# A change to a kernel

A Trainium2 kernel in raw Bass. Each change is traced through the code before it is run; then its result is given, and at the end why.

## The inputs

The reference program's inputs, by name, type and shape:

~~~text
L0_attn_x: float32 [4, 2048, 512]
L0_attn_mu_r: float32 [512]
L0_attn_mu_k: float32 [512]
L0_attn_mu_v: float32 [512]
L0_attn_wkv_w: float32 [512]
L0_attn_wkv_u: float32 [512]
L0_attn_Wr: float32 [512, 512]
L0_attn_Wk: float32 [512, 512]
L0_attn_Wv: float32 [512, 512]
L0_attn_Wo: float32 [512, 512]
L0_ffn_W1: float32 [2048, 512]
L0_ffn_W2: float32 [512, 2048]
L0_ffn_W3: float32 [2048, 512]
~~~

## The kernel

This version passes the check below. Parts that the changes do not touch are left out, as marked.

~~~python
from contextlib import ExitStack
import concourse.bass as bass
import numpy as np
from concourse import mybir
B, T, C, H = 4, 2048, 512, 2048
P = 128
N = 512
CHUNKS = B * T // N
CHUNKS_PER_ROW = T // N
KT = C // P
TT = N // P
FT = H // P
EPS = 1e-5
START = -1e38
LAG = 2
RING = 4
RAW = 4
MIX_AHEAD = 3
HID_SLOTS = 3
FLIP_AT = 12
def unit_order():
    order = [(q, kt) for q in ("k", "v", "r") for kt in range(KT)]
    for j in range(FT):
        order += [("w1", j), ("w3", j)]
        if j >= LAG:
            order.append(("w2", j - LAG))
        c, behind = divmod(j - 5, 4)
        if behind == 0 and c >= 0:
            order.append(("wo", c))
    return order + [("w2", FT - 2), ("wo", KT - 1), ("w2", FT - 1)]
UNITS = unit_order()
UNIT_AT = {u: n for n, u in enumerate(UNITS)}
NU = len(UNITS)
PLAIN = [u for u in UNITS if u[0] != "w2"]
PLAIN_AT = {u: m for m, u in enumerate(PLAIN)}
RESIDENT = PLAIN[1::4]
RESIDENT_AT = {u: n for n, u in enumerate(RESIDENT)}
EARLY = 5
STREAMED = [u for u in UNITS if u not in RESIDENT_AT]
STREAMED_AT = {u: n for n, u in enumerate(STREAMED)}
TURNS = len(STREAMED) // RING
assert len(STREAMED) % RING == 0
POOL_COLUMNS, DVE_COLUMNS = slice(0, 224), slice(224, C)
def split_in_step(j):
    return [m for m, u in enumerate(PLAIN) if m >= 14 and (
        u[1] == j + 1 if u[0] != "wo" else (4 * u[1] + 5 if u[1] < KT - 1 else FT) == j + 1)]
def w2_split_in_step(j):
    return range(FT * j // 3, FT * (j + 1) // 3) if j < 3 else ()
def of_slot(units, slot):
    return [u for u in units if u in STREAMED_AT and STREAMED_AT[u] % RING == slot]
def build(nc, x, w_units, vectors, hadamard, identity, out):
    f32, f32r = mybir.dt.float32, mybir.dt.float32r
    ALU, ACT = mybir.AluOpType, mybir.ActivationFunctionType
    split = nc.dram_tensor("split_units", [NU, P, 2 * C], f32, kind="Internal").ap()
# ... lines 55 to 57 left out
    with ctx:
        def sb(name, shape, dt=f32, stack=ctx):
            return stack.enter_context(nc.sbuf_tensor(name, shape, dt))
        def sem(name):
            return ctx.enter_context(nc.semaphore(name))
        ident = sb("ident", [P, P])
        had = sb("had", [P, P])
        vec = sb("vec", [P, 5, KT])
# ... lines 66 to 78 left out
        banks = [ctx.enter_context(nc.psum_tensor(f"bank{i}", [P, N], f32)) for i in range(4)]
        acc = [ctx.enter_context(nc.psum_tensor(f"acc{i}", [P, C], f32)) for i in range(TT)]
        xn = sb("xn", [P, TT, C])
        xt = sb("xt", [P, KT, N + 1])
        xs = sb("xs", [P, 2, KT, N], f32r)
        mixf = [sb(f"mixf{i}", [P, N]) for i in range(MIX_AHEAD)]
        mix = [sb(f"mix{i}", [P, 2, N], f32r) for i in range(MIX_AHEAD)]
        kvr = sb("kvr", [P, 3, KT, N])
        hidf = [sb(f"hidf{i}", [P, N]) for i in range(HID_SLOTS)]
        hid = [sb(f"hid{i}", [P, 2, N], f32r) for i in range(HID_SLOTS)]
        raw = [sb(f"raw{i}", [P, C]) for i in range(RAW)]
        ring = [sb(f"ring{i}", [P, 2, C], f32r) for i in range(RING)]
        resident = [sb(f"resident{i}", [P, 2, C], f32r) for i in range(EARLY)]
        with ExitStack() as early:
            fly = [sb(f"fly{i}", [P, FT, C], f32, early) for i in range(2)]
        att = [sb(f"att{i}", [P, 2, N], f32r) for i in range(2)]
        tmp = [sb(f"tmp{i}", [P, N]) for i in range(7)]
        pab = sb("pab", [P, 3, N + 1])
        res = sb("res", [P, TT, C])
        resident += [sb(f"resident{i}", [P, 2, C], f32r) for i in range(EARLY, len(RESIDENT))]
        per = {}
        def counted(name, n):
            s = sem(name)
            per[s.name] = n
            return s
        const_loaded = sem("const_loaded")
        const_made = sem("const_made")
        decay_made = sem("decay_made")
        w2_loaded = [sem(f"w2_loaded{i}") for i in range(4)]
        raw_loaded = [sem(f"raw_loaded{i}") for i in range(RAW)]
        w2_stored = [sem(f"w2_stored{i}") for i in range(2)]
        unit_stored = [sem(f"unit_stored{i}") for i in range(RING)]
        x_loaded = counted("x_loaded", 16)
        res_loaded = counted("res_loaded", 16)
        out_stored = counted("out_stored", 16)
        slot_loaded = [counted(f"slot_loaded{i}", 16 * TURNS) for i in range(RING)]
        w2_psum = sem("w2_psum")
        w2_copied = sem("w2_copied")
        fly_dve = sem("fly_dve")
        fly_pool = sem("fly_pool")
        w2_hi, w2_lo = sem("w2_hi"), sem("w2_lo")
        unit_hi, unit_lo = sem("unit_hi"), sem("unit_lo")
        unit_done = counted("unit_done", NU)
        rkv_bank = counted("rkv_bank", 9)
        xt_psum = counted("xt_psum", KT)
# ... lines 124 to 147 left out
        def wait(eng, s, t, k):
            value = t * per[s.name] + k
            if not isinstance(value, int) or value > 0:
                eng.wait_ge(s, value)
        def wait_unit(eng, t, unit):
            wait(eng, unit_done, t, UNIT_AT[unit] + 1)
        def wait_item(eng, t, n):
            wait(eng, unit_done, t, n + 1 if n >= 0 else n + 13 - NU)
        block = ctx.enter_context(nc.Block())
        def over_chunks(eng, chunk):
            chunk(0)
            with eng.Fori(1, CHUNKS - 1) as t:
                chunk(t)
            chunk(CHUNKS - 1)
        def is_last(t):
            return isinstance(t, int) and t == CHUNKS - 1
        @block.sync
        def _(sp):
            def rows(a, t):
                return a[bass.ds(t * N, N), :].rearrange("(t p) c -> p t c", p=P)
            def load_x(t):
                wait(sp, xt_psum, t - 1, KT)
                sp.dma_start(xn[:, :, :], rows(x, t)).then_inc(x_loaded, 16)
            def load_residual(t):
                if isinstance(t, int) and t == 0:
                    sp.wait_ge(w2_lo, FT)
                wait(sp, out_stored, t - 1, 16)
                sp.dma_start(res[:, :, :], rows(x, t)).then_inc(res_loaded, 16)
            def store(t):
                wait(sp, out_ready, t, TT)
                sp.dma_start(rows(out, t), res[:, :, :]).then_inc(out_stored, 16)
            def load_unit(t, unit):
                n = STREAMED_AT[unit]
                wait(sp, unit_done, t, UNIT_AT[STREAMED[n - RING]] + 1 - (NU if n < RING else 0))
                sp.dma_start(ring[n % RING][:, :, :].bitcast(f32),
                             split[UNIT_AT[unit]].rearrange("p (a c) -> p a c", a=2))\
                    .then_inc(slot_loaded[n % RING], 16)
            def load_raw(m):
                if m >= RAW:
                    sp.wait_ge(unit_lo, m + 1 - RAW)
                name, i = PLAIN[m]
                sp.dma_start(raw[m % RAW][:, :], w_units[name][i]).then_inc(raw_loaded[m % RAW], 16)
            def store_w2(j):
                sp.wait_ge(w2_lo, j + 1)
                sp.dma_start(split[UNIT_AT["w2", j]].rearrange("p (a c) -> p a c", a=2),
                             att[j % 2][:, :, :].bitcast(f32)).then_inc(w2_stored[j % 2], 16)
            def first_chunk():
                for n, unit in enumerate(UNITS):
                    if unit[0] == "w1":
                        for j in w2_split_in_step(unit[1]):
                            store_w2(j)
                    if unit[0] == "w2":
                        i, j = STREAMED_AT[unit], unit[1]
                        sp.wait_ge(w2_stored[j % 2], 16 * (j // 2 + 1))
                        stored = of_slot([u for u in PLAIN if UNIT_AT[u] < n], i % RING)
                        sp.wait_ge(unit_stored[i % RING], 16 * len(stored))
                        load_unit(0, unit)
                        continue
                    m = PLAIN_AT[unit]
                    sp.wait_ge(unit_lo, m + 1)
                    if unit in STREAMED_AT:
                        sp.dma_start(split[n].rearrange("p (a c) -> p a c", a=2),
                                     ring[STREAMED_AT[unit] % RING][:, :, :].bitcast(f32))\
                            .then_inc(unit_stored[STREAMED_AT[unit] % RING], 16)
                    if m + RAW < len(PLAIN):
                        load_raw(m + RAW)
                    if unit == ("w1", 1):
                        load_x(1)
                    if unit == ("w1", 6):
                        load_residual(0)
            def chunk(t):
                for n, unit in enumerate(STREAMED):
                    load_unit(t, unit)
                    if n == 4 and not is_last(t):
                        load_x(t + 1)
                    if n == 9:
                        store(t - 1)
                    if n == 20:
                        load_residual(t)
            sp.dma_start(xn[:, :, :], rows(x, 0)).then_inc(x_loaded, 16)
            sp.dma_start(ident[:, :], identity).then_inc(const_loaded, 16)
            sp.dma_start(vec[:, :, :], vectors).then_inc(const_loaded, 16)
            for m in range(RAW):
                load_raw(m)
            sp.dma_start(had[:, :], hadamard).then_inc(const_loaded, 16)
            for i in range(4):
                sp.dma_start(fly[0][:, 4 * i:4 * i + 4, :],
                             w_units["w2"][4 * i:4 * i + 4].rearrange("j p c -> p j c")).then_inc(w2_loaded[i], 16)
            first_chunk()
            for i in range(RING):
                sp.wait_ge(unit_stored[i], 16 * len(of_slot(PLAIN, i)))
            with sp.Fori(1, CHUNKS - 1) as t:
                chunk(t)
            chunk(CHUNKS - 1)
            store(CHUNKS - 1)
            wait(sp, out_stored, CHUNKS - 1, 16)
        def butterflies(eng, done, half_stage, cols):
            stage, difference = divmod(half_stage, 2)
            h = 2 ** stage
            view = "p (g two h) c -> p g two h c"
            src, dst = (fly[(stage + i) % 2][:, :, :].rearrange(view, two=2, h=h) for i in (1, 0))
            if not stage:
                eng.wait_ge(w2_copied, FT)
            elif not difference:
                eng.wait_ge(done, 2 * stage)
            for g in range(FT // (2 * h)):
                last = eng.tensor_tensor(dst[:, g, difference, :, cols], src[:, g, 0, :, cols],
                                         src[:, g, 1, :, cols], ALU.subtract if difference else ALU.add)
            last.then_inc(done, 1)
        @block.gpsimd
        def _(pool):
            def inverse_root(t):
                wait(pool, var_ready, t, 1)
                pool.tensor_tensor(rstd[:, :], var_eps[:, :], half[:, :], ALU.pow).then_inc(rstd_ready, 1)
            pool.wait_ge(const_made, 1)
            inverse_root(0)
            for i in range(8):
                butterflies(pool, fly_pool, i, POOL_COLUMNS)
            inverse_root(1)
            with pool.Fori(2, CHUNKS) as t:
                inverse_root(t)
        @block.tensor
        def _(pe):
            def weights(t, unit):
                first = isinstance(t, int) and t == 0
                if first and unit in PLAIN_AT:
                    pe.wait_ge(unit_lo, PLAIN_AT[unit] + 1)
                if unit in RESIDENT_AT:
                    return resident[RESIDENT_AT[unit]]
                n = STREAMED_AT[unit]
                w2 = of_slot([("w2", j) for j in range(FT)], n % RING)
                if first and unit in w2:
                    pe.wait_ge(slot_loaded[n % RING], 16 * (w2.index(unit) + 1))
                elif not first:
                    wait(pe, slot_loaded[n % RING], t, 16 * (n // RING + 1 + len(w2) - TURNS))
                return ring[n % RING]
            def transposes(t, kts, into):
                wait(pe, xn_ready, t, TT)
                for kt in kts:
                    for tt in range(TT):
                        last = pe.transpose(banks[into + kt % 2][:, tt * P:(tt + 1) * P],
                                            xn[:, tt, kt * P:(kt + 1) * P], ident[:, :])
                    last.then_inc(xt_psum, 1)
# ... lines 291 to 345 left out
            def ffn_down(t, j):
                wait(pe, hid_hi, t, j + 1)
                wait(pe, hid_lo, t, j + 1)
                down(t, ("w2", j), hid[j % HID_SLOTS], first=j == 0, final=j == FT - 1)
            def att_down(t, c):
                wait(pe, att_hi, t, c + 1)
                wait(pe, att_lo, t, c + 1)
                down(t, ("wo", c), att[c % 2])
            def chunk(t):
                for n in range(12):
                    rkv_item(t, n)
                for j in range(FT):
                    up(t, j)
                    if j in (FLIP_AT, FLIP_AT + 1) and not is_last(t):
                        wait(pe, hid_full, t, j)
                        transposes(t + 1, (0, 1) if j == FLIP_AT else (2, 3), 2 - 2 * (j % 2))
                    if j >= LAG:
                        ffn_down(t, j - LAG)
                    if j >= 5 and j % 4 == 1:
                        att_down(t, (j - 5) // 4)
                ffn_down(t, FT - 2)
                att_down(t, KT - 1)
                ffn_down(t, FT - 1)
            pe.wait_ge(const_loaded, 48)
            transposes(0, (0, 1), 2)
            transposes(0, (2, 3), 0)
            for j in range(FT):
                pe.wait_ge(w2_loaded[j // 4], 16)
                if j >= TT:
                    pe.wait_ge(w2_copied, j + 1 - TT)
                pe.matmul(acc[j % TT][:, :], had[:, :], fly[0][:, j, :], start=True, stop=True).then_inc(w2_psum, 1)
            over_chunks(pe, chunk)
        @block.scalar
        def _(act):
            def mix_first(t, n):
                q, kt = divmod(n, KT)
                if n == 0:
                    wait(act, xt_copied, t, KT)
                    wait(act, shift_ready, t, 1)
                wait(act, mix_lo, t, n + 1 - MIX_AHEAD)
                act.activation(mixf[n % MIX_AHEAD][:, :], xt[:, kt, 0:N], ACT.Copy,
                               scale=one_less_mu[:, q, kt:kt + 1]).then_inc(mix_prev, 1)
            def mix_second(t, n):
                wait(act, mix_full, t, n + 1)
                wait_item(act, t, n - MIX_AHEAD)
                act.activation(mix[n % MIX_AHEAD][:, 0, :], mixf[n % MIX_AHEAD][:, :],
                               ACT.Copy).then_inc(mix_hi, 1)
            def evacuate(t, q):
                for m in range(KT):
                    if m < KT - 1:
                        wait(act, rkv_bank, t, 3 * q + m + 1)
                    else:
                        wait_item(act, t, 4 * q + 3)
                    if q == 0 and m == 0:
                        wait(act, att_full, t - 1, KT)
                    act.activation(kvr[:, q, m, :], banks[m][:, :], ACT.Tanh if q == 2 else ACT.Copy,
                                   scale=0.5 if q == 2 else 1.0).then_inc(kvr_ready, 1)
            def copy_xt(t, kts, bank):
                wait(act, shift_ready, t, 1)
                for kt in kts:
                    wait(act, xt_psum, t, kt + 1)
                    act.activation(xt[:, kt, 1:N + 1], banks[bank + kt % 2][:, :],
                                   ACT.Copy).then_inc(xt_copied, 1)
            def split_hi(m):
                unit = PLAIN[m]
                act.wait_ge(raw_loaded[m % RAW], 16 * (m // RAW + 1))
                if unit in RESIDENT_AT:
                    dst = resident[RESIDENT_AT[unit]]
                    if RESIDENT_AT[unit] == EARLY:
                        act.wait_ge(w2_lo, FT)
                else:
                    n = STREAMED_AT[unit]
                    dst = ring[n % RING]
                    if n >= RING:
                        act.wait_ge(unit_done, UNIT_AT[STREAMED[n - RING]] + 1)
                        stored = of_slot([u for u in PLAIN[:m]], n % RING)
                        act.wait_ge(unit_stored[n % RING], 16 * len(stored))
                act.activation(dst[:, 0, :], raw[m % RAW][:, :], ACT.Copy,
                               scale=0.5 if unit[0] == "wo" else 1.0).then_inc(unit_hi, 1)
            def split_w2_hi(j):
                if j == 0:
                    act.wait_ge(fly_dve, 8)
                    act.wait_ge(fly_pool, 8)
                if j >= 2:
                    act.wait_ge(w2_stored[j % 2], 16 * (j // 2))
                act.activation(att[j % 2][:, 0, :], fly[1][:, j, :], ACT.Copy).then_inc(w2_hi, 1)
            def exponentials(t, c):
                for i, a in enumerate((0, 1, 4, 5)):
                    wait(act, exp_arg, t, 4 * c + i + 1)
                    act.activation(tmp[a][:, :], tmp[a][:, :], ACT.Exp).then_inc(wkv_exp, 1)
            def chunk(t):
                first = isinstance(t, int) and t == 0
                wait(act, unit_done, t, UNIT_AT[("w3", FT - 1)] + 1 - NU)
                for kt in range(KT):
                    act.activation(xs[:, 0, kt, :], xt[:, kt, 1:N + 1], ACT.Copy).then_inc(xs_hi, 1)
                mix_first(t, MIX_AHEAD)
                for n in range(12):
                    if n % KT == KT - 1:
                        evacuate(t, n // KT)
                    if n + MIX_AHEAD < 12:
                        mix_second(t, n + MIX_AHEAD)
                    if n + MIX_AHEAD + 1 < 12:
                        mix_first(t, n + MIX_AHEAD + 1)
                    if first and n + RAW < 14:
                        split_hi(n + RAW)
                exponentials(t, 0)
                for j in range(FT):
                    f = hidf[j % HID_SLOTS]
                    wait_unit(act, t, ("w1", j))
                    wait(act, hid_lo, t, j + 1 - HID_SLOTS)
                    act.activation(f[:, :], banks[2 * (j % 2)][:, :], ACT.Tanh, scale=0.5)\
                        .then_inc(gate_tanh, 1)
                    if j in (FLIP_AT, FLIP_AT + 1) and not is_last(t):
                        copy_xt(t + 1, (0, 1) if j == FLIP_AT else (2, 3), 2 - 2 * (j % 2))
                    wait(act, hid_full, t, j + 1)
                    wait(act, unit_done, t, UNIT_AT[("w2", (j - HID_SLOTS) % FT)] + 1
                         - (NU if j < HID_SLOTS else 0))
                    act.activation(hid[j % HID_SLOTS][:, 0, :], f[:, :], ACT.Copy).then_inc(hid_hi, 1)
                    if first:
                        for m in split_in_step(j):
                            split_hi(m)
                        for i in w2_split_in_step(j):
                            split_w2_hi(i)
                    c, stage = divmod(j + 1, 4)
                    if stage == 0 and c < KT:
                        exponentials(t, c)
                    if stage == 3:
                        wait(act, att_full, t, c + 1)
                        if first and c < 2:
                            act.wait_ge(w2_stored[c], 8 * FT)
                        wait(act, unit_done, t, UNIT_AT[("wo", (c - 2) % KT)] + 1 - (NU if c < 2 else 0))
                        act.activation(att[c % 2][:, 0, :], tmp[6][:, :], ACT.Copy).then_inc(att_hi, 1)
                if not is_last(t):
                    mix_first(t + 1, 0)
                    for n in range(MIX_AHEAD):
                        if n + 1 < MIX_AHEAD:
                            mix_first(t + 1, n + 1)
                        mix_second(t + 1, n)
            act.wait_ge(const_loaded, 48)
            act.activation(exp_w[:, :], vec[:, 3, :], ACT.Exp).then_inc(decay_made, 1)
            act.wait_ge(decay_made, 1)
            act.activation(decay[:, :], exp_w[:, :], ACT.Copy, scale=-1.0).then_inc(decay_made, 1)
            for m in range(2):
                split_hi(m)
            act.wait_ge(const_made, 2)
            copy_xt(0, (0, 1), 2)
            copy_xt(0, (2, 3), 0)
            mix_first(0, 0)
            for n in range(MIX_AHEAD):
                if n + 1 < MIX_AHEAD:
                    mix_first(0, n + 1)
                mix_second(0, n)
            for m in range(2, RAW):
                split_hi(m)
            for j in range(FT):
                act.wait_ge(w2_psum, j + 1)
                act.activation(fly[1][:, j, :], acc[j % TT][:, :], ACT.Copy,
                               scale=0.5 / float(np.sqrt(H))).then_inc(w2_copied, 1)
            over_chunks(act, chunk)
        @block.vector
        def _(dve):
            steps = [0, 0]
            def step(ins):
                steps[0] += 1
                ins.then_inc(vec_step, 1)
                return steps[0]
            def wait_step(base, k):
                dve.wait_ge(vec_step, base + k)
            def token_stats(t, tt):
                if tt == 0:
                    wait(dve, x_loaded, t, 16)
                return step(dve.bn_stats(stats[:, tt, :], xn[:, tt, :]))
            def token_mean_var(tt):
                return step(dve.bn_aggr(mean_var[:, tt, :], stats[:, tt, :]))
            def add_eps(base, ready):
                wait_step(base, ready)
                dve.tensor_scalar(var_eps[:, :], mean_var[:, :, 1], EPS, None, ALU.add).then_inc(var_ready, 1)
            def normalise(t, tt):
                wait(dve, rstd_ready, t, 1)
                dve.tensor_scalar(xn[:, tt, :], xn[:, tt, :], mean_var[:, tt, 0:1], rstd[:, tt:tt + 1],
                                  ALU.subtract, ALU.mult).then_inc(xn_ready, 1)
            def mix_item(t, n):
                q, kt = divmod(n, KT)
                f = mixf[n % MIX_AHEAD]
                wait(dve, mix_prev, t, n + 1)
                dve.scalar_tensor_tensor(f[:, :], xt[:, kt, 1:N + 1], vec[:, q, kt:kt + 1], f[:, :],
                                         ALU.mult, ALU.add).then_inc(mix_full, 1)
            def mix_rest(t, n):
                f, m = mixf[n % MIX_AHEAD], mix[n % MIX_AHEAD]
                wait(dve, mix_hi, t, n + 1)
                dve.tensor_tensor(m[:, 1, :], f[:, :], m[:, 0, :].bitcast(f32), ALU.subtract)\
                    .then_inc(mix_lo, 1)
            def mix_items(t, first, end):
                mix_item(t, first)
                for n in range(first + 1, end):
                    mix_item(t, n)
                    mix_rest(t, n - 1)
                mix_rest(t, end - 1)
            def shift(t):
                dve.tensor_scalar(xt[:, :, 0:1], xt[:, :, N:N + 1],
                                  keep[:, bass.ds(t, 1)], None, ALU.mult).then_inc(shift_ready, 1)
            def wkv(t, base, c, stage, at):
# ... lines 548 to 583 left out
                else:
# ... lines 585 to 594 left out
                    dve.scalar_tensor_tensor(tmp[6][:, :], th, 1.0, tmp[6][:, :], ALU.add,
                                             ALU.mult).then_inc(att_full, 1)
            def att_rest(t, c):
                wait(dve, att_hi, t, c + 1)
                dve.tensor_tensor(att[c % 2][:, 1, :], tmp[6][:, :], att[c % 2][:, 0, :].bitcast(f32),
                                  ALU.subtract).then_inc(att_lo, 1)
            def split_lo(m):
                unit = PLAIN[m]
                dst = resident[RESIDENT_AT[unit]] if unit in RESIDENT_AT else ring[STREAMED_AT[unit] % RING]
                dve.wait_ge(unit_hi, m + 1)
                dve.scalar_tensor_tensor(dst[:, 1, :], raw[m % RAW][:, :], 0.5 if unit[0] == "wo" else 1.0,
                                         dst[:, 0, :].bitcast(f32), ALU.mult, ALU.subtract).then_inc(unit_lo, 1)
            def split_w2_lo(j):
                dve.wait_ge(w2_hi, j + 1)
                dve.tensor_tensor(att[j % 2][:, 1, :], fly[1][:, j, :], att[j % 2][:, 0, :].bitcast(f32),
                                  ALU.subtract).then_inc(w2_lo, 1)
            def chunk(t):
                steps[0] = 0
                first = isinstance(t, int) and t == 0
# ... lines 614 to 618 left out
                for n in range(MIX_AHEAD, 12):
# ... lines 620 to 622 left out
                    if n == 7:
                        for kt in range(KT):
                            wait(dve, xs_hi, t, kt + 1)
                            dve.tensor_tensor(xs[:, 1, kt, :], xt[:, kt, 1:N + 1],
                                              xs[:, 0, kt, :].bitcast(f32), ALU.subtract).then_inc(xs_lo, 1)
                    if first:
                        split_lo(n + RAW - MIX_AHEAD)
                        if n >= 4:
                            butterflies(dve, fly_dve, n - 4, DVE_COLUMNS)
                if first:
                    split_lo(13)
                    dve.wait_ge(fly_pool, 8)
                    dve.wait_ge(fly_dve, 8)
                wkv(t, base, 0, 0, at)
                for j in range(FT):
                    f, h, b = hidf[j % HID_SLOTS], hid[j % HID_SLOTS], 2 * (j % 2)
                    wait(dve, gate_tanh, t, j + 1)
                    g = step(dve.scalar_tensor_tensor(f[:, :], f[:, :], 1.0, banks[b][:, :], ALU.add, ALU.mult))
                    wait_unit(dve, t, ("w3", j))
                    wait_step(base, g)
                    dve.tensor_tensor(f[:, :], f[:, :], banks[b + 1][:, :], ALU.mult).then_inc(hid_full, 1)
                    if first:
                        for m in split_in_step(j):
                            split_lo(m)
                        for i in w2_split_in_step(j):
                            split_w2_lo(i)
                    c, stage = divmod(j + 1, 4)
                    if stage == 0:
                        att_rest(t, c - 1)
# ... lines 652 to 685 left out
            step(dve.memset(keep3[:, :].rearrange("p (s a) -> p s a", a=3)[:, 0:CHUNKS + 1:rows, :], 0.0))
            step(dve.memset(reset3[:, :].rearrange("p (s a) -> p s a", a=3)[:, 0:CHUNKS + 1:rows, 0], START))
            step(dve.memset(carry[:, :, 0], START))
            dve.wait_ge(const_loaded, 48)
            dve.tensor_scalar(one_less_mu[:, :, :], vec[:, 0:3, :], -1.0, 1.0, ALU.mult, ALU.add)\
                .then_inc(const_made, 1)
            dve.wait_ge(decay_made, 2)
            for tt in range(TT):
                wait_step(0, token_stats(0, tt))
                done = token_mean_var(tt)
            add_eps(0, done)
            for tt in range(TT):
                normalise(0, tt)
            dve.memset(xt[:, :, 0], 0.0).then_inc(shift_ready, 1)
            steps[1] = steps[0]
            for m in range(2):
                split_lo(m)
            mix_items(0, 0, MIX_AHEAD)
            for m in range(2, RAW):
                split_lo(m)
            over_chunks(dve, chunk)
STEPS = 15 * KT + FT + 2 * TT
def _square_units(w):
    return np.ascontiguousarray(w.T).reshape(KT, P, C)
def _up_units(w):
    return np.ascontiguousarray(w.reshape(FT, P, KT, P).transpose(0, 3, 2, 1)).reshape(FT, P, KT * P)
def kernel(L0_attn_x, L0_attn_mu_r, L0_attn_mu_k, L0_attn_mu_v, L0_attn_wkv_w, L0_attn_wkv_u,
# ... lines 713 to 721 left out
    vectors = np.stack([np.asarray(v).reshape(KT, P).T for v in
                        (L0_attn_mu_k, L0_attn_mu_v, L0_attn_mu_r, L0_attn_wkv_w, L0_attn_wkv_u)], axis=1)
    hadamard = np.ones((1, 1), np.float32)
    while len(hadamard) < P:
        hadamard = np.block([[hadamard, hadamard], [hadamard, -hadamard]])
# ... lines 727 to 733 left out
    ap = {n: nc.dram_tensor(n, a.shape, mybir.dt.from_np(a.dtype), kind="ExternalInput").ap()
          for n, a in arrays.items()}
    out = nc.dram_tensor("out", (B * T, C), mybir.dt.float32, kind="ExternalOutput").ap()
# ... lines 737 to 741 left out
~~~

## The check

Each version is built for the chip and then run in the instruction-level simulator with its race detector on. The run must end, and the outputs must be finite and agree with the reference within bounds. A version can fail by a data race, a semaphore race, a deadlock, NaN or inf, wrong values, a read of memory that it has not written, or a refusal by the build. The simulator fills memory that was never written with NaN and refuses most reads of bytes that still belong to an earlier tile.

## Change 1, to the kernel above

~~~diff
--- before.py
+++ after.py
@@ -31,23 +31,27 @@
 UNITS = unit_order()
 UNIT_AT = {u: n for n, u in enumerate(UNITS)}
 NU = len(UNITS)
-PLAIN = [u for u in UNITS if u[0] != "w2"]
-PLAIN_AT = {u: m for m, u in enumerate(PLAIN)}
-RESIDENT = PLAIN[1::4]
+RESIDENT = [u for u in UNITS if u[0] != "w2"][1::4]
 RESIDENT_AT = {u: n for n, u in enumerate(RESIDENT)}
-EARLY = 5
+EARLY = RESIDENT[:4]
 STREAMED = [u for u in UNITS if u not in RESIDENT_AT]
 STREAMED_AT = {u: n for n, u in enumerate(STREAMED)}
 TURNS = len(STREAMED) // RING
 assert len(STREAMED) % RING == 0
-POOL_COLUMNS, DVE_COLUMNS = slice(0, 224), slice(224, C)
+SPLIT_AHEAD = 4
+BY_POOL = [u for u in UNITS[12:] if u[0] in ("w2", "w3")]
+BY_DVE = [u for u in UNITS if u not in BY_POOL]
+RAW_ORDER = [u for u in UNITS if u[0] != "w2"]
+STORED = [u for u in UNITS if u not in EARLY]
+POOL_COLUMNS, DVE_COLUMNS = slice(0, 304), slice(304, C)
+def in_slot(units, slot):
+    return [u for u in units if u not in EARLY and UNIT_AT[u] % RING == slot]
 def split_in_step(j):
-    return [m for m, u in enumerate(PLAIN) if m >= 14 and (
-        u[1] == j + 1 if u[0] != "wo" else (4 * u[1] + 5 if u[1] < KT - 1 else FT) == j + 1)]
-def w2_split_in_step(j):
-    return range(FT * j // 3, FT * (j + 1) // 3) if j < 3 else ()
-def of_slot(units, slot):
-    return [u for u in units if u in STREAMED_AT and STREAMED_AT[u] % RING == slot]
+    return [u for u in units_of_step(j + 1) if UNIT_AT[u] >= 14]
+def units_of_step(j):
+    return [u for u in UNITS[12:] if (
+        j == (u[1] if u[0] in ("w1", "w3") else min(u[1] + LAG, FT) if u[0] == "w2"
+              else min(4 * u[1] + 5, FT)))]
 def build(nc, x, w_units, vectors, hadamard, identity, out):
     f32, f32r = mybir.dt.float32, mybir.dt.float32r
     ALU, ACT = mybir.AluOpType, mybir.ActivationFunctionType
@@ -84,29 +88,33 @@
         mixf = [sb(f"mixf{i}", [P, N]) for i in range(MIX_AHEAD)]
         mix = [sb(f"mix{i}", [P, 2, N], f32r) for i in range(MIX_AHEAD)]
         kvr = sb("kvr", [P, 3, KT, N])
-        hidf = [sb(f"hidf{i}", [P, N]) for i in range(HID_SLOTS)]
+        hidf = [sb(f"hidf{i}", [P, N]) for i in range(HID_SLOTS - 1)]
         hid = [sb(f"hid{i}", [P, 2, N], f32r) for i in range(HID_SLOTS)]
         raw = [sb(f"raw{i}", [P, C]) for i in range(RAW)]
         ring = [sb(f"ring{i}", [P, 2, C], f32r) for i in range(RING)]
-        resident = [sb(f"resident{i}", [P, 2, C], f32r) for i in range(EARLY)]
+        res = sb("res", [P, TT, C])
+        resident = [sb(f"resident{i}", [P, 2, C], f32r) for i in range(len(EARLY))]
         with ExitStack() as early:
             fly = [sb(f"fly{i}", [P, FT, C], f32, early) for i in range(2)]
         att = [sb(f"att{i}", [P, 2, N], f32r) for i in range(2)]
         tmp = [sb(f"tmp{i}", [P, N]) for i in range(7)]
         pab = sb("pab", [P, 3, N + 1])
-        res = sb("res", [P, TT, C])
-        resident += [sb(f"resident{i}", [P, 2, C], f32r) for i in range(EARLY, len(RESIDENT))]
+        hidf.append(sb(f"hidf{HID_SLOTS - 1}", [P, N]))
+        resident += [sb(f"resident{i}", [P, 2, C], f32r) for i in range(len(EARLY), len(RESIDENT))]
         per = {}
         def counted(name, n):
             s = sem(name)
             per[s.name] = n
             return s
-        const_loaded = sem("const_loaded")
+        ident_loaded = sem("ident_loaded")
+        vec_loaded = sem("vec_loaded")
+        had_loaded = sem("had_loaded")
         const_made = sem("const_made")
         decay_made = sem("decay_made")
+        x0_loaded = [sem(f"x0_loaded{i}") for i in range(TT)]
         w2_loaded = [sem(f"w2_loaded{i}") for i in range(4)]
         raw_loaded = [sem(f"raw_loaded{i}") for i in range(RAW)]
-        w2_stored = [sem(f"w2_stored{i}") for i in range(2)]
+        late_loaded = sem("late_loaded")
         unit_stored = [sem(f"unit_stored{i}") for i in range(RING)]
         x_loaded = counted("x_loaded", 16)
         res_loaded = counted("res_loaded", 16)
@@ -116,8 +124,8 @@
         w2_copied = sem("w2_copied")
         fly_dve = sem("fly_dve")
         fly_pool = sem("fly_pool")
-        w2_hi, w2_lo = sem("w2_hi"), sem("w2_lo")
-        unit_hi, unit_lo = sem("unit_hi"), sem("unit_lo")
+        unit_hi = sem("unit_hi")
+        lo_dve, lo_pool = sem("lo_dve"), sem("lo_pool")
         unit_done = counted("unit_done", NU)
         rkv_bank = counted("rkv_bank", 9)
         xt_psum = counted("xt_psum", KT)
@@ -161,6 +169,15 @@
             chunk(CHUNKS - 1)
         def is_last(t):
             return isinstance(t, int) and t == CHUNKS - 1
+        def place(unit):
+            return resident[RESIDENT_AT[unit]] if unit in EARLY else ring[UNIT_AT[unit] % RING]
+        def source(unit):
+            return fly[1][:, unit[1], :] if unit[0] == "w2" else raw[RAW_ORDER.index(unit) % RAW][:, :]
+        def wait_split(eng, unit):
+            if unit in BY_POOL:
+                eng.wait_ge(lo_pool, BY_POOL.index(unit) + 1)
+            else:
+                eng.wait_ge(lo_dve, BY_DVE.index(unit) + 1)
         @block.sync
         def _(sp):
             def rows(a, t):
@@ -169,74 +186,63 @@
                 wait(sp, xt_psum, t - 1, KT)
                 sp.dma_start(xn[:, :, :], rows(x, t)).then_inc(x_loaded, 16)
             def load_residual(t):
-                if isinstance(t, int) and t == 0:
-                    sp.wait_ge(w2_lo, FT)
                 wait(sp, out_stored, t - 1, 16)
                 sp.dma_start(res[:, :, :], rows(x, t)).then_inc(res_loaded, 16)
             def store(t):
                 wait(sp, out_ready, t, TT)
                 sp.dma_start(rows(out, t), res[:, :, :]).then_inc(out_stored, 16)
-            def load_unit(t, unit):
-                n = STREAMED_AT[unit]
-                wait(sp, unit_done, t, UNIT_AT[STREAMED[n - RING]] + 1 - (NU if n < RING else 0))
-                sp.dma_start(ring[n % RING][:, :, :].bitcast(f32),
-                             split[UNIT_AT[unit]].rearrange("p (a c) -> p a c", a=2))\
-                    .then_inc(slot_loaded[n % RING], 16)
             def load_raw(m):
                 if m >= RAW:
-                    sp.wait_ge(unit_lo, m + 1 - RAW)
-                name, i = PLAIN[m]
+                    wait_split(sp, RAW_ORDER[m - RAW])
+                name, i = RAW_ORDER[m]
                 sp.dma_start(raw[m % RAW][:, :], w_units[name][i]).then_inc(raw_loaded[m % RAW], 16)
-            def store_w2(j):
-                sp.wait_ge(w2_lo, j + 1)
-                sp.dma_start(split[UNIT_AT["w2", j]].rearrange("p (a c) -> p a c", a=2),
-                             att[j % 2][:, :, :].bitcast(f32)).then_inc(w2_stored[j % 2], 16)
             def first_chunk():
                 for n, unit in enumerate(UNITS):
-                    if unit[0] == "w1":
-                        for j in w2_split_in_step(unit[1]):
-                            store_w2(j)
-                    if unit[0] == "w2":
-                        i, j = STREAMED_AT[unit], unit[1]
-                        sp.wait_ge(w2_stored[j % 2], 16 * (j // 2 + 1))
-                        stored = of_slot([u for u in PLAIN if UNIT_AT[u] < n], i % RING)
-                        sp.wait_ge(unit_stored[i % RING], 16 * len(stored))
-                        load_unit(0, unit)
-                        continue
-                    m = PLAIN_AT[unit]
-                    sp.wait_ge(unit_lo, m + 1)
-                    if unit in STREAMED_AT:
+                    wait_split(sp, unit)
+                    if unit not in EARLY:
                         sp.dma_start(split[n].rearrange("p (a c) -> p a c", a=2),
-                                     ring[STREAMED_AT[unit] % RING][:, :, :].bitcast(f32))\
-                            .then_inc(unit_stored[STREAMED_AT[unit] % RING], 16)
-                    if m + RAW < len(PLAIN):
-                        load_raw(m + RAW)
+                                     ring[n % RING][:, :, :].bitcast(f32)).then_inc(unit_stored[n % RING], 16)
+                    if unit in RAW_ORDER and RAW_ORDER.index(unit) + RAW < len(RAW_ORDER):
+                        load_raw(RAW_ORDER.index(unit) + RAW)
                     if unit == ("w1", 1):
                         load_x(1)
                     if unit == ("w1", 6):
                         load_residual(0)
             def chunk(t):
+                second = isinstance(t, int) and t == 1
                 for n, unit in enumerate(STREAMED):
-                    load_unit(t, unit)
+                    before = UNIT_AT[STREAMED[n - RING]] + 1 if n >= RING else (
+                        0 if second else UNIT_AT[STREAMED[n - RING]] + 1 - NU)
+                    wait(sp, unit_done, t, before)
+                    sp.dma_start(ring[n % RING][:, :, :].bitcast(f32),
+                                 split[UNIT_AT[unit]].rearrange("p (a c) -> p a c", a=2))\
+                        .then_inc(slot_loaded[n % RING], 16)
+                    if second and n < len(RESIDENT) - len(EARLY):
+                        late = RESIDENT[len(EARLY) + n]
+                        sp.dma_start(resident[len(EARLY) + n][:, :, :].bitcast(f32),
+                                     split[UNIT_AT[late]].rearrange("p (a c) -> p a c", a=2))\
+                            .then_inc(late_loaded, 16)
                     if n == 4 and not is_last(t):
                         load_x(t + 1)
                     if n == 9:
                         store(t - 1)
                     if n == 20:
                         load_residual(t)
-            sp.dma_start(xn[:, :, :], rows(x, 0)).then_inc(x_loaded, 16)
-            sp.dma_start(ident[:, :], identity).then_inc(const_loaded, 16)
-            sp.dma_start(vec[:, :, :], vectors).then_inc(const_loaded, 16)
-            for m in range(RAW):
-                load_raw(m)
-            sp.dma_start(had[:, :], hadamard).then_inc(const_loaded, 16)
+            sp.dma_start(ident[:, :], identity).then_inc(ident_loaded, 16)
+            for tt in range(TT):
+                sp.dma_start(xn[:, tt, :], x[tt * P:(tt + 1) * P, :]).then_inc(x0_loaded[tt], 16)
+            sp.dma_start(had[:, :], hadamard).then_inc(had_loaded, 16)
+            sp.dma_start(vec[:, :, :], vectors).then_inc(vec_loaded, 16)
             for i in range(4):
                 sp.dma_start(fly[0][:, 4 * i:4 * i + 4, :],
                              w_units["w2"][4 * i:4 * i + 4].rearrange("j p c -> p j c")).then_inc(w2_loaded[i], 16)
+            for m in range(RAW):
+                load_raw(m)
             first_chunk()
             for i in range(RING):
-                sp.wait_ge(unit_stored[i], 16 * len(of_slot(PLAIN, i)))
-            with sp.Fori(1, CHUNKS - 1) as t:
+                sp.wait_ge(unit_stored[i], 16 * len(in_slot(UNITS, i)))
+            chunk(1)
+            with sp.Fori(2, CHUNKS - 1) as t:
                 chunk(t)
             chunk(CHUNKS - 1)
             store(CHUNKS - 1)
@@ -263,23 +269,28 @@
             inverse_root(0)
             for i in range(8):
                 butterflies(pool, fly_pool, i, POOL_COLUMNS)
+            for i, unit in enumerate(BY_POOL):
+                pool.wait_ge(unit_hi, UNIT_AT[unit] + 1)
+                if unit == ("w2", 0):
+                    pool.wait_ge(fly_dve, 8)
+                    pool.wait_ge(fly_pool, 8)
+                pool.tensor_tensor(place(unit)[:, 1, :], source(unit), place(unit)[:, 0, :].bitcast(f32),
+                                   ALU.subtract).then_inc(lo_pool, 1)
             inverse_root(1)
             with pool.Fori(2, CHUNKS) as t:
                 inverse_root(t)
         @block.tensor
         def _(pe):
             def weights(t, unit):
-                first = isinstance(t, int) and t == 0
-                if first and unit in PLAIN_AT:
-                    pe.wait_ge(unit_lo, PLAIN_AT[unit] + 1)
+                if isinstance(t, int) and t == 0:
+                    wait_split(pe, unit)
+                    return place(unit)
                 if unit in RESIDENT_AT:
+                    if isinstance(t, int) and t == 1 and unit not in EARLY:
+                        pe.wait_ge(late_loaded, 16 * (len(RESIDENT) - len(EARLY)))
                     return resident[RESIDENT_AT[unit]]
                 n = STREAMED_AT[unit]
-                w2 = of_slot([("w2", j) for j in range(FT)], n % RING)
-                if first and unit in w2:
-                    pe.wait_ge(slot_loaded[n % RING], 16 * (w2.index(unit) + 1))
-                elif not first:
-                    wait(pe, slot_loaded[n % RING], t, 16 * (n // RING + 1 + len(w2) - TURNS))
+                wait(pe, slot_loaded[n % RING], t - 1, 16 * (n // RING + 1))
                 return ring[n % RING]
             def transposes(t, kts, into):
                 wait(pe, xn_ready, t, TT)
@@ -366,9 +377,10 @@
                 ffn_down(t, FT - 2)
                 att_down(t, KT - 1)
                 ffn_down(t, FT - 1)
-            pe.wait_ge(const_loaded, 48)
+            pe.wait_ge(ident_loaded, 16)
             transposes(0, (0, 1), 2)
             transposes(0, (2, 3), 0)
+            pe.wait_ge(had_loaded, 16)
             for j in range(FT):
                 pe.wait_ge(w2_loaded[j // 4], 16)
                 if j >= TT:
@@ -406,29 +418,20 @@
                     wait(act, xt_psum, t, kt + 1)
                     act.activation(xt[:, kt, 1:N + 1], banks[bank + kt % 2][:, :],
                                    ACT.Copy).then_inc(xt_copied, 1)
-            def split_hi(m):
-                unit = PLAIN[m]
-                act.wait_ge(raw_loaded[m % RAW], 16 * (m // RAW + 1))
-                if unit in RESIDENT_AT:
-                    dst = resident[RESIDENT_AT[unit]]
-                    if RESIDENT_AT[unit] == EARLY:
-                        act.wait_ge(w2_lo, FT)
-                else:
-                    n = STREAMED_AT[unit]
-                    dst = ring[n % RING]
-                    if n >= RING:
-                        act.wait_ge(unit_done, UNIT_AT[STREAMED[n - RING]] + 1)
-                        stored = of_slot([u for u in PLAIN[:m]], n % RING)
-                        act.wait_ge(unit_stored[n % RING], 16 * len(stored))
-                act.activation(dst[:, 0, :], raw[m % RAW][:, :], ACT.Copy,
-                               scale=0.5 if unit[0] == "wo" else 1.0).then_inc(unit_hi, 1)
-            def split_w2_hi(j):
-                if j == 0:
+            def split_hi(unit):
+                n = UNIT_AT[unit]
+                if unit[0] == "w2":
                     act.wait_ge(fly_dve, 8)
                     act.wait_ge(fly_pool, 8)
-                if j >= 2:
-                    act.wait_ge(w2_stored[j % 2], 16 * (j // 2))
-                act.activation(att[j % 2][:, 0, :], fly[1][:, j, :], ACT.Copy).then_inc(w2_hi, 1)
+                else:
+                    m = RAW_ORDER.index(unit)
+                    act.wait_ge(raw_loaded[m % RAW], 16 * (m // RAW + 1))
+                before = in_slot(UNITS[:n], n % RING)
+                if unit not in EARLY and before:
+                    act.wait_ge(unit_done, UNIT_AT[before[-1]] + 1)
+                    act.wait_ge(unit_stored[n % RING], 16 * len(before))
+                act.activation(place(unit)[:, 0, :], source(unit), ACT.Copy,
+                               scale=0.5 if unit[0] == "wo" else 1.0).then_inc(unit_hi, 1)
             def exponentials(t, c):
                 for i, a in enumerate((0, 1, 4, 5)):
                     wait(act, exp_arg, t, 4 * c + i + 1)
@@ -446,8 +449,8 @@
                         mix_second(t, n + MIX_AHEAD)
                     if n + MIX_AHEAD + 1 < 12:
                         mix_first(t, n + MIX_AHEAD + 1)
-                    if first and n + RAW < 14:
-                        split_hi(n + RAW)
+                    if first and n < 10:
+                        split_hi(UNITS[n + SPLIT_AHEAD])
                 exponentials(t, 0)
                 for j in range(FT):
                     f = hidf[j % HID_SLOTS]
@@ -462,17 +465,13 @@
                          - (NU if j < HID_SLOTS else 0))
                     act.activation(hid[j % HID_SLOTS][:, 0, :], f[:, :], ACT.Copy).then_inc(hid_hi, 1)
                     if first:
-                        for m in split_in_step(j):
-                            split_hi(m)
-                        for i in w2_split_in_step(j):
-                            split_w2_hi(i)
+                        for unit in split_in_step(j):
+                            split_hi(unit)
                     c, stage = divmod(j + 1, 4)
                     if stage == 0 and c < KT:
                         exponentials(t, c)
                     if stage == 3:
                         wait(act, att_full, t, c + 1)
-                        if first and c < 2:
-                            act.wait_ge(w2_stored[c], 8 * FT)
                         wait(act, unit_done, t, UNIT_AT[("wo", (c - 2) % KT)] + 1 - (NU if c < 2 else 0))
                         act.activation(att[c % 2][:, 0, :], tmp[6][:, :], ACT.Copy).then_inc(att_hi, 1)
                 if not is_last(t):
@@ -481,12 +480,10 @@
                         if n + 1 < MIX_AHEAD:
                             mix_first(t + 1, n + 1)
                         mix_second(t + 1, n)
-            act.wait_ge(const_loaded, 48)
+            act.wait_ge(vec_loaded, 16)
             act.activation(exp_w[:, :], vec[:, 3, :], ACT.Exp).then_inc(decay_made, 1)
             act.wait_ge(decay_made, 1)
             act.activation(decay[:, :], exp_w[:, :], ACT.Copy, scale=-1.0).then_inc(decay_made, 1)
-            for m in range(2):
-                split_hi(m)
             act.wait_ge(const_made, 2)
             copy_xt(0, (0, 1), 2)
             copy_xt(0, (2, 3), 0)
@@ -495,12 +492,12 @@
                 if n + 1 < MIX_AHEAD:
                     mix_first(0, n + 1)
                 mix_second(0, n)
-            for m in range(2, RAW):
-                split_hi(m)
             for j in range(FT):
                 act.wait_ge(w2_psum, j + 1)
                 act.activation(fly[1][:, j, :], acc[j % TT][:, :], ACT.Copy,
                                scale=0.5 / float(np.sqrt(H))).then_inc(w2_copied, 1)
+            for unit in UNITS[:SPLIT_AHEAD]:
+                split_hi(unit)
             over_chunks(act, chunk)
         @block.vector
         def _(dve):
@@ -512,8 +509,10 @@
             def wait_step(base, k):
                 dve.wait_ge(vec_step, base + k)
             def token_stats(t, tt):
-                if tt == 0:
-                    wait(dve, x_loaded, t, 16)
+                if isinstance(t, int) and t == 0:
+                    dve.wait_ge(x0_loaded[tt], 16)
+                elif tt == 0:
+                    wait(dve, x_loaded, t - 1, 16)
                 return step(dve.bn_stats(stats[:, tt, :], xn[:, tt, :]))
             def token_mean_var(tt):
                 return step(dve.bn_aggr(mean_var[:, tt, :], stats[:, tt, :]))
@@ -598,16 +597,13 @@
                 wait(dve, att_hi, t, c + 1)
                 dve.tensor_tensor(att[c % 2][:, 1, :], tmp[6][:, :], att[c % 2][:, 0, :].bitcast(f32),
                                   ALU.subtract).then_inc(att_lo, 1)
-            def split_lo(m):
-                unit = PLAIN[m]
-                dst = resident[RESIDENT_AT[unit]] if unit in RESIDENT_AT else ring[STREAMED_AT[unit] % RING]
-                dve.wait_ge(unit_hi, m + 1)
-                dve.scalar_tensor_tensor(dst[:, 1, :], raw[m % RAW][:, :], 0.5 if unit[0] == "wo" else 1.0,
-                                         dst[:, 0, :].bitcast(f32), ALU.mult, ALU.subtract).then_inc(unit_lo, 1)
-            def split_w2_lo(j):
-                dve.wait_ge(w2_hi, j + 1)
-                dve.tensor_tensor(att[j % 2][:, 1, :], fly[1][:, j, :], att[j % 2][:, 0, :].bitcast(f32),
-                                  ALU.subtract).then_inc(w2_lo, 1)
+            def split_lo(unit):
+                if unit in BY_POOL:
+                    return
+                dve.wait_ge(unit_hi, UNIT_AT[unit] + 1)
+                dve.scalar_tensor_tensor(place(unit)[:, 1, :], source(unit), 0.5 if unit[0] == "wo" else 1.0,
+                                         place(unit)[:, 0, :].bitcast(f32), ALU.mult,
+                                         ALU.subtract).then_inc(lo_dve, 1)
             def chunk(t):
                 steps[0] = 0
                 first = isinstance(t, int) and t == 0
@@ -626,11 +622,11 @@
                             dve.tensor_tensor(xs[:, 1, kt, :], xt[:, kt, 1:N + 1],
                                               xs[:, 0, kt, :].bitcast(f32), ALU.subtract).then_inc(xs_lo, 1)
                     if first:
-                        split_lo(n + RAW - MIX_AHEAD)
+                        split_lo(UNITS[n + SPLIT_AHEAD - MIX_AHEAD])
                         if n >= 4:
                             butterflies(dve, fly_dve, n - 4, DVE_COLUMNS)
                 if first:
-                    split_lo(13)
+                    split_lo(UNITS[13])
                     dve.wait_ge(fly_pool, 8)
                     dve.wait_ge(fly_dve, 8)
                 wkv(t, base, 0, 0, at)
@@ -642,10 +638,8 @@
                     wait_step(base, g)
                     dve.tensor_tensor(f[:, :], f[:, :], banks[b + 1][:, :], ALU.mult).then_inc(hid_full, 1)
                     if first:
-                        for m in split_in_step(j):
-                            split_lo(m)
-                        for i in w2_split_in_step(j):
-                            split_w2_lo(i)
+                        for unit in split_in_step(j):
+                            split_lo(unit)
                     c, stage = divmod(j + 1, 4)
                     if stage == 0:
                         att_rest(t, c - 1)
@@ -686,7 +680,7 @@
             step(dve.memset(keep3[:, :].rearrange("p (s a) -> p s a", a=3)[:, 0:CHUNKS + 1:rows, :], 0.0))
             step(dve.memset(reset3[:, :].rearrange("p (s a) -> p s a", a=3)[:, 0:CHUNKS + 1:rows, 0], START))
             step(dve.memset(carry[:, :, 0], START))
-            dve.wait_ge(const_loaded, 48)
+            dve.wait_ge(vec_loaded, 16)
             dve.tensor_scalar(one_less_mu[:, :, :], vec[:, 0:3, :], -1.0, 1.0, ALU.mult, ALU.add)\
                 .then_inc(const_made, 1)
             dve.wait_ge(decay_made, 2)
@@ -698,11 +692,9 @@
                 normalise(0, tt)
             dve.memset(xt[:, :, 0], 0.0).then_inc(shift_ready, 1)
             steps[1] = steps[0]
-            for m in range(2):
-                split_lo(m)
             mix_items(0, 0, MIX_AHEAD)
-            for m in range(2, RAW):
-                split_lo(m)
+            for unit in UNITS[:SPLIT_AHEAD]:
+                split_lo(unit)
             over_chunks(dve, chunk)
 STEPS = 15 * KT + FT + 2 * TT
 def _square_units(w):
~~~

### Trace

1. The diff, in order.
- Tables: `PLAIN` goes. `EARLY` becomes the first four residents. `BY_POOL` holds w3 and w2 units, `BY_DVE` the rest. Butterfly columns become 304/208.
- Buffers: `res` moves ahead of `fly`, four residents stay ahead of it, and `hidf[2]` moves into the freed `fly` space.
- Semaphores: `const_loaded` is split in three; `x0_loaded`, `late_loaded`, `lo_dve` and `lo_pool` are new; `w2_hi`, `w2_lo`, `w2_stored` and `unit_lo` go.
- SP: every non-early unit is stored from slot `UNIT_AT % 4`. Chunk 1 is peeled and loads the eight late residents.
- Pool: a loop of low-half splits stands between the butterflies and `inverse_root(1)`.
- PE: `weights` uses `place` in chunk 0 and the `t - 1` base later.
- ACT and DVE: splits follow `UNITS`; w2 reads `fly[1]` directly.

2. Space. Ahead of `fly`, printed buffers are ident, had and vec 1104, xn 8192, xt 8208, xs 16384, mixf 6144, mix 12288, kvr 24576, two hidf 4096, hid 12288, raw 8192, ring 16384, res 8192 and four residents 16384. They sum to 142432 bytes. With `fly` at 65536 the peak is 207968, against about 208 KiB. That leaves about 4,900 bytes for the left-out small tensors, whose sizes are not printed. The printed lines show no refusal.

3. Does the overlay damage `fly[1]`, now read through chunk 0? From the `fly` base: att 8192, tmp to 22528, pab (3·513·4 = 6156) to 28684, `hidf[2]` to 30752. `fly[1]` begins at 32768, so these lie in `fly[0]`. `resident[4]` spans 30752 to 34848 and does reach `fly[1]`, but in chunk 0 `place` sends late residents to the ring. Their first write is SP's chunk 1 DMA, behind all `unit_stored` waits and `unit_done` ≥ 64. Every store followed `wait_split`, hence the ACT and low-half reads. Closed.

4. Who orders `hidf[2]` after the last read of `fly[0]`? ACT writes it at j=2. At j=1 ACT runs `split_hi(("w2", 0))`, with `act.wait_ge(fly_dve, 8)` and `act.wait_ge(fly_pool, 8)`. Stage 3 reads `fly[0]` and writes `fly[1]`, so both counts cover it. DVE waits for both before `wkv`. Closed.

5. Do the unit counts agree? ACT splits units 0-3, then 4-13 in n=0..9, then `units_of_step(j+1)`: j=0 gives 14,15; j=1 gives 16,17,18; j=4 gives 25-28; j=12 gives 51-54 as step 13; j=15 gives 61 (w2 14), 62 (wo 3), 63 (w2 15). This is `UNITS` order, so `unit_hi` ≥ n+1 names unit n. DVE handles 0-3, then 4-12, and returns on 13 (w3 0), which is Pool's. Each low counter has one incrementing engine and its list is ordered. The counts hold.

6. Slot reuse: unit 28 needs unit 24 (w2 2) done and stored; unit 45 needs 41 (wo 1), whose `att_lo` comes from DVE at j=7, before ACT's j=10; unit 58 needs 54 (wo 2), whose `att_lo` comes at j=11. The placement of `hid_lo` is left out. No slot cycle follows from the printed lines. Raw reuse waits for the low half, which follows the high half.

7. Chunk 1 loads: 64 units, 12 resident, 52 streamed, 13 turns. The first four loads wait for `unit_done` ≥ 64. PE waits for `slot_loaded` 16·(n//4+1) with base 0. `late_loaded` reaches 128 after n=7, whose load waits only for unit 4 of chunk 1. Closed.

8. Operand legality: Pool's `tensor_tensor` subtract reads and writes SBUF only (raw, `fly[1]`, ring or resident). The Trainium skill, GPSIMD Engine Reference, bars GpSimd from PSUM, and no operand here is there. Scale 1.0 fits w2 and w3; wo, with 0.5, stays on DVE. Legal.

9. What stands behind the new Pool loop on its in-order stream? `inverse_root(1)` now follows all of `BY_POOL`. The last entry is `("w2", 15)`, unit 63, so `pool.wait_ge(unit_hi, 64)` must pass first. Before the change `inverse_root(1)` came right after the butterflies. Who needs it, and when?

10. DVE's `normalise(1, tt)` has `wait(dve, rstd_ready, t, 1)`. The printed increment of `rstd_ready` is the one in `inverse_root`, so chunk 1 needs its second execution. The per-chunk constant is left out, but one increment per chunk is what this line makes. `normalise` gives `xn_ready`.

11. PE in chunk 0 at j=12: `if j in (FLIP_AT, FLIP_AT + 1) and not is_last(t)` holds for t=0, and `transposes(1, (0, 1), 2)` opens with `wait(pe, xn_ready, t, TT)`. The prologue supplied only four increments, for tokens of chunk 0. The other four need `normalise(1, …)`.

12. ACT in chunk 0 at j=12: after the tanh it runs `copy_xt(1, (0, 1), 2)`, which waits for `xt_psum` ≥ 1·4+1 = 5. Those transposes stand behind step 11. How far is `unit_hi` then? ACT finished `split_in_step(11)`, step 12, units 48-50, so `unit_hi` is 51. Units 51-54 are split only after `copy_xt` in the same trip, and unit 63 at j=15.

13. Could another order break it? ACT, PE and Pool each follow their own stream, and a wait holds everything behind it. Pool can finish unit 50 at most, then stands at unit 52 (w3 13), which needs `unit_hi` ≥ 53. The ring closes: Pool waits for ACT's `unit_hi`, ACT for PE's `xt_psum`, PE for DVE's `xn_ready`, DVE for Pool's `rstd_ready`. Placement of chunk 1's statistics in the left-out DVE lines does not matter, since `normalise` itself carries the wait.

14. Weighing. No earlier race follows from the printed overlay, ring or load lines. The space margin is unconfirmed but nothing shows it exceeded. The ring of step 13 is met at j=12 of chunk 0 on every schedule. The forecast is a deadlock, with `inverse_root(1)` queued behind splits that can only arrive after it.

Verdict before the run: it deadlocks (chance of passing: 2 in 100).

### Result

The version deadlocked.

~~~text
DeadlockException: Deadlock detected!
simulate(): machine quiescent with 55 timeline(s) still parked — deadlock:
  core 0 I-1510: parked on SemWait { wait: SyncWait { sync_type: semaphore, id: 134, ant_name: Some("lo_dve"), wait_mode: sem_ge_imm, wait_value: Some(23), wait_reg: None }, receive_overhead_ns: 29 }
  core 0 I-1528: parked on DeviceAc
~~~

## Trying a fix

Steps 9 to 13 found this ring. The message's `lo_dve` ≥ 23 awaits `("w1", 9)`, unit 38, which DVE splits at j=8; DVE therefore likely stops in `normalise(1, tt)` before that split, earlier than step 12's j=12. The second parked line is cut.

~~~diff
--- before.py
+++ after.py
@@ -271,4 +271,6 @@
                 butterflies(pool, fly_pool, i, POOL_COLUMNS)
             for i, unit in enumerate(BY_POOL):
+                if unit == ("w3", 9):
+                    inverse_root(1)
                 pool.wait_ge(unit_hi, UNIT_AT[unit] + 1)
                 if unit == ("w2", 0):
@@ -277,5 +279,4 @@
                 pool.tensor_tensor(place(unit)[:, 1, :], source(unit), place(unit)[:, 0, :].bitcast(f32),
                                    ALU.subtract).then_inc(lo_pool, 1)
-            inverse_root(1)
             with pool.Fori(2, CHUNKS) as t:
                 inverse_root(t)
~~~

`inverse_root(1)` now follows `("w2", 6)`, whose high half ACT makes at j=7, and precedes `("w3", 9)`, needed only from j=9. Pool can thus serve DVE's likely stop before the j=8 split. The risk is the left-out place of `add_eps`: behind a need for unit 39 it would form a new ring. Counts and space stay unchanged; a race hidden by the deadlock remains possible. Chance of passing: 84 in 100.

The patched version passed the check.

The run confirms that moving `inverse_root(1)` cures the ring; the patched version was not run on a chip. That DVE stops in `normalise(1, tt)` before its j=8 split, and that `add_eps` comes early enough, were guesses at left-out lines; the pass bears out only the second. The try's "Steps 9 to 13 found this ring" says too much: steps 9 and 10 found the misplaced call, but the ring of step 13 is likely not the one that the run met. In the patch Pool's splits from `("w3", 9)` on stand behind the wait for chunk 1's `var_ready`. Just ahead of `("w2", 6)` would likely serve too.

## Why change 1 failed

The rule that decides the case comes from the code: each engine's stream is in order, and a semaphore wait holds everything behind it. So a call that another engine needs must not stand behind a wait that can be met only after that engine has got past its need for the call. Before the change `inverse_root(1)` came directly after the butterflies, with no `unit_hi` wait ahead of it. A chip would hang too.

The trace in hindsight. The forecast of a deadlock was right. Steps 9 and 10 decided it. Step 12 is false for this run where it puts ACT at `copy_xt` with "`unit_hi` is 51": DVE had not split unit 38, so `unit_hi` was likely about 38. Step 13's ring through `xt_psum` is therefore not the one met; likely `hid_full` joins ACT to DVE. Step 13 is also likely false for this run where it stands Pool at unit 52: with `unit_hi` at 38, Pool stands at unit 39, `("w3", 9)`. Step 14's "met at j=12 of chunk 0 on every schedule" is false: the stop comes before DVE's split of trip j=8. Step 13 set aside the left-out DVE placement, which fixes that point. The patched version settles the space doubt of step 2 and the ring doubt of step 6 for the build and simulator.

To carry over. When a loop of waiting work is put ahead of an existing call on one engine's in-order stream, find who needs that call's increment and whether any wait of the loop can be met only after that need is served. Check the earliest consumer, since it fixes where the run stops.
